# A change to a kernel

A Trainium2 kernel in raw Bass. Each change is traced through the code before it is run; then its result is given, and at the end why.

## The inputs

From the reference program:

~~~python
kernel_name = 'mk_conv_preact_d1_conv_nchw64_r2_aed84a'
~~~

The reference program's inputs, by name, type and shape:

~~~text
x: float32 [8, 32, 64, 64]
L0_conv_deconv_w: float32 [4, 32, 32, 3, 3]
L0_conv_deconv_b: float32 [4, 32]
L0_conv_off_w: float32 [4, 18, 32, 3, 3]
L0_conv_off_b: float32 [4, 18]
L0_conv_dcn_w: float32 [4, 32, 32, 3, 3]
L0_conv_dcn_b: float32 [4, 32]
L0_conv_fin_off_w: float32 [18, 64, 3, 3]
L0_conv_fin_off_b: float32 [18]
L0_conv_fin_dcn_w: float32 [32, 64, 3, 3]
L0_conv_fin_dcn_b: float32 [32]
~~~

## The kernel

This version passes the check below. Parts that the changes do not touch are left out, as marked.

~~~python
import concourse.bass as bass
import numpy as np
from concourse import mybir
from contextlib import ExitStack
ACT = mybir.ActivationFunctionType
ALU = mybir.AluOpType
AX = mybir.AxisListType
F32 = mybir.dt.float32
BF16 = mybir.dt.bfloat16
I32 = mybir.dt.int32
LAYERS = 4
GROUPS = 2
IMG = 4
CH = 32
SIDE = 64
TAPS = 9
PIX = SIDE * SIDE
XP = SIDE + 2
XSIZE = XP * XP
MARGIN = 6
HP = SIDE + 2 * MARGIN
HSIZE = HP * HP
BLK = 4
# ... lines 24 to 32 stand in the diff
    def __init__(self, kind, sources):
        self.kind, self.sources = kind, sources
        self.tiles = 1 if kind == 0 else 2
        self.margin = 3 if kind == 0 else MARGIN
        self.win = BLK + 2 * self.margin
        self.rows = self.win // self.tiles
        self.npos = self.rows * self.win
        self.cols = 32 if kind == 0 else 16
        self.px = BLK * self.cols
        self.chunks = PIX // self.px
        self.blocks = self.cols // BLK
# ... lines 44 to 63 left out
        self.slot = {use: n for n, use in enumerate(order)}
        self.after = {}
        for n in range(len(self.parts)):
            self.after.setdefault(min(2 + n, ngr - 3), []).append(n)
def build(nc, t):
    ctx = ExitStack()
    with ctx:
        def sb(name, shape, dt=F32):
# ... lines 72 to 77 stand in the diff
        A = sb("A", [128, 2, 36 * BIG])
        VT = sb("VT", [128, 16, 128])
        WIN = sb("WIN", [128, 4 * 256])
        AXY = sb("AXY", [128, 2, 3 * 512])
# ... lines 82 to 106 stand in the diff
        weights_loaded = sem("weights_loaded")
        x_loaded = [sem(f"x_loaded{g}") for g in range(GROUPS)]
        gn_step = sem("gn_step")
        gn_done = sem("gn_done")
        gn_root = sem("gn_root")
# ... lines 112 to 118 stand in the diff
        off_free = sem("off_free")
# ... lines 120 to 125 stand in the diff
        win_full = sem("win_full")
        ring_full = sem("ring_full")
        ring_free = sem("ring_free")
        clamp_done = sem("clamp_done")
        hats_full = sem("hats_full")
        smp_full = sem("smp_full")
# ... lines 132 to 138 stand in the diff
        def x_view(group, row, col, rows, cols):
            start = group * XSIZE + row * XP + col
            return X[:, bass.ds(start, rows * XP)].rearrange("p (r c) -> p r c", c=XP)[:, :, 0:cols]
        def h_view(source, row, col, rows, cols):
            start = source * HSIZE + (row + MARGIN) * HP + col + MARGIN
            return H[:, bass.ds(start, rows * HP)].rearrange("p (r c) -> p r c", c=HP)[:, :, 0:cols]
# ... lines 145 to 155 left out
        def wait_alone(eng, semaphore, value):
            eng.wait_ge(semaphore, value)
            eng.sem_inc(passed, 1)
# ... lines 159 to 179 left out
        def sampling(eng, bar_count, final, body, fallback, clears=False):
            barrier(eng, bar_count)
            kind = eng.value_load(FLAG[0:1, 0:1], min_val=0, max_val=2)
            sources = 2 if final else 1
# ... lines 184 to 198 left out
        def turns(sh):
            n = 2
            ngr = len(sh.groups)
            T = dict(window=0, transpose=1, keep=2)
# ... lines 203 to 214 left out
        def turn_base(T, c, p=None):
            per_chunk = WINDOWS * T["n"] + 5
            return c * per_chunk + (2 if p is None else 2 + p * T["n"]) + 1
        block = ctx.enter_context(nc.Block())
        @block.sync
        def _(sp):
            for g in range(GROUPS):
# ... lines 222 to 227 stand in the diff
                sp.wait_ge(gn_done, g + 1)
# ... lines 229 to 265 stand in the diff
                    if first:
                        stage(sh, 0, 0)
                        stage(sh, 1, 1)
                    elif not last:
                        sp.wait_ge(ring_full, (c - 1) * sh.uses + coord_last + 1)
                        stage(sh, c + 1, 1 - par)
                chunk_loop(sp, sh, body, lambda c: None)
            def fallback(sh):
                T = turns(sh)
# ... lines 275 to 282 stand in the diff
                                 gn_store[bass.ds(group, 1)].rearrange("a p (r c) -> p (a r) c", c=SIDE)).then_inc(final_loaded, 16)
                    sp.wait_ge(copied, 1)
# ... lines 285 to 298 stand in the diff
            else:
                wait_alone(eng, weights_loaded, 16 * N_LOADS * (layer + 1))
        @block.tensor
        def _(pe):
# ... lines 303 to 339 stand in the diff
            def sample(sh, source, first, par, tile_of):
                for w in range(4):
                    out = PS[:, w // 2, 144 * (w % 2):144 * (w % 2) + 144]
                    for n in range(sh.tiles):
                        a = A[0:sh.npos, par, n * 36 * sh.px:(n + 1) * 36 * sh.px].rearrange(
                            "p (k y x) -> p k y x", k=36, y=BLK)
                        for img in range(IMG):
                            q = slice(CH * img, CH * (img + 1))
                            mm = nc.tensor.matmul(
# ... lines 349 to 353 left out
            def deform(sh, slot):
                for s in range(sh.sources):
                    for k in range(TAPS):
                        rhs = smp_px(s, 0, sh.blocks).rearrange("p (w k a) -> p w k a", k=TAPS, a=BPIX)[:, :, k, :]
                        mm = nc.tensor.matmul(P[slot][:, 0, 0:sh.px], CW[:, s, 128 * k:128 * (k + 1)], rhs,
                                              start=s == 0 and k == 0, stop=s == sh.sources - 1 and k == TAPS - 1)
                return mm
            def transpose(sh, slot, i, n, column):
                return nc.tensor.transpose(P[slot][0:sh.npos, column // 4, 128 * (column % 4):128 * (column % 4) + 128],
                                           win_view(sh, i)[:, n * sh.npos:(n + 1) * sh.npos], IDENT[:, :])
            def body_of(sh):
                tile_of = lambda s, w, n: (s * sh.blocks + w) * sh.tiles + n
                def use(c, name, j=0):
                    n = sh.slot[name, j]
                    pe.wait_ge(ring_free, c * sh.uses + n + 1)
                    return n % 2
                def part(c, n, par):
                    pe.wait_ge(hats_full, (c + 1) * len(sh.groups))
# ... lines 372 to 378 stand in the diff
                            pe.wait_ge(smp_free, c * len(sh.parts) + 1)
                            slot = use(c, "deform")
                            deform(sh, slot).then_inc(ring_full, 1)
                        elif first and ("deform", 0) == sh.order[sh.slot["coord", j] - 1]:
# ... lines 383 to 389 stand in the diff
                    for j in range(sh.jobs):
                        pe.wait_ge(win_full, c * sh.jobs + j + 1)
                        slot = use(c, "window", j)
                        for i in range(4):
                            ws = i + (4 * (j % 2) if sh.kind == 0 else 0)
                            for n in range(sh.tiles):
                                mm = transpose(sh, slot, ws, n, i * sh.tiles + n)
                        mm.then_inc(ring_full, 1)
                def tail(c):
# ... lines 399 to 402 left out
                    deform(sh, 0).then_inc(ring_full, 1)
                chunk_loop(pe, sh, body, tail)
            def fallback(sh):
                T = turns(sh)
                def chunk(c, par):
                    coord_half[0] = par
                    with pe.Fori(0, WINDOWS) as p:
                        base = turn_base(T, c, p)
                        pe.wait_ge(turn, base + T["transpose"])
                        for s in range(sh.sources):
                            for n in range(sh.tiles):
                                mm = transpose(sh, 0, s, n, s * sh.tiles + n)
# ... lines 415 to 421 stand in the diff
                    pe.wait_ge(turn, turn_base(T, c, WINDOWS))
                    deform_sum(sh).then_inc(turn, 1)
                def deform_sum(sh):
                    for s in range(sh.sources):
                        for k in range(TAPS):
                            rhs = smp_px(s, 4, 4).rearrange("p (w k a) -> p w k a", k=TAPS, a=BPIX)[:, :, k, :]
                            mm = nc.tensor.matmul(P[0][:, 0, 0:sh.px], CW[:, s, 128 * k:128 * (k + 1)], rhs,
                                                  start=s == 0 and k == 0, stop=s == sh.sources - 1 and k == TAPS - 1)
                    return mm
                with pe.Fori(0, sh.chunks // 2) as pair:
                    chunk(2 * pair, 0)
                    chunk(2 * pair + 1, 1)
# ... lines 434 to 440 stand in the diff
                offset_conv(2 if final else 1)
                sampling(pe, bar_count, final, body_of, fallback)
            each_step(pe, layer_start, step)
# ... lines 444 to 450 stand in the diff
            def raster(sh, slot):
                return P[slot][:, 0, 0:sh.px].rearrange("p (w y x) -> p y w x", w=sh.blocks, y=BLK)
            def tmp_view(sh):
                return TMP[:, 0:sh.px].rearrange("p (y w x) -> p y w x", y=BLK, w=sh.blocks)
            def body_of(sh, final):
                ngr = len(sh.groups)
                def out_act(c, slot):
                    act.wait_ge(res_done, c + 1)
                    nc.scalar.activation(tmp_view(sh), raster(sh, slot), ACT.Identity if final else ACT.Relu,
                                         bias=BIAS[:, 1:2]).then_inc(ring_free, 1)
# ... lines 461 to 465 left out
                def body(c, par, first, last):
                    for j in range(ngr):
                        if ("deform", 0) == sh.order[sh.slot["coord", j] - 1]:
                            n = sh.slot["deform", 0]
                            act.wait_ge(ring_full, c * sh.uses + n + 1)
# ... lines 471 to 475 left out
                        act.wait_ge(ring_full, c * sh.uses + n + 1)
# ... lines 477 to 486 left out
                    for j in range(sh.jobs):
                        n = sh.slot["window", j]
                        act.wait_ge(ring_full, c * sh.uses + n + 1)
                        count = 4 * sh.tiles
                        vt = VT[0:sh.npos, j * count:(j + 1) * count, :]
                        src = P[n % 2][0:sh.npos, 0:sh.tiles, :].rearrange("p a (b c) -> p (a b) c", c=128)
                        nc.scalar.activation(vt, src, ACT.Copy).then_inc(ring_free, 1)
                def tail(c):
                    for n in range(len(sh.parts)):
                        read_part(c - 1, n)
                    act.wait_ge(ring_full, c * sh.uses + 1)
                    out_act(c - 1, 0)
                chunk_loop(act, sh, body, tail)
            def fallback_of(sh, final):
                T = turns(sh)
                with act.Fori(0, sh.chunks) as c:
                    with act.Fori(0, WINDOWS) as p:
                        base = turn_base(T, c, p)
                        wait_alone(act, turn, base + T["keep"])
                        count = sh.sources * sh.tiles
                        nc.scalar.activation(VT[:, 0:count, :], P[0][:, 0, 0:128 * count].rearrange(
                            "p (a b) -> p a b", b=128), ACT.Copy).then_inc(turn, 1)
                        for j in range(len(sh.groups)):
                            wait_alone(act, turn, base + T["abs", j])
# ... lines 511 to 519 stand in the diff
                                                 ACT.Copy).then_inc(turn, 1)
                    wait_alone(act, turn, turn_base(T, c, WINDOWS) + 1)
                    nc.scalar.activation(tmp_view(sh), raster(sh, 0), ACT.Identity if final else ACT.Relu,
# ... lines 523 to 531 stand in the diff
            each_step(act, layer_start, step)
# ... lines 533 to 544 stand in the diff
                    last = nc.vector.bn_stats(stats[:, i, :], A[:, g, 512 * i:512 * (i + 1)])
                last.then_inc(gn_step, 1)
                dve.wait_ge(gn_step, done + 1)
                nc.vector.bn_aggr(MX[:, 4 * g:4 * g + 2], stats).then_inc(gn_step, 1)
                dve.wait_ge(gn_step, done + 2)
                nc.vector.tensor_scalar_add(MX[:, 4 * g + 1:4 * g + 2], MX[:, 4 * g + 1:4 * g + 2], EPS).then_inc(gn_step, 1)
                dve.wait_ge(gn_root, g + 1)
                nc.vector.reciprocal(MX[:, 4 * g + 3:4 * g + 4], MX[:, 4 * g + 2:4 * g + 3]).then_inc(gn_step, 1)
                dve.wait_ge(gn_step, done + 4)
# ... lines 554 to 575 stand in the diff
                a = A[0:sh.npos, par, 0:sh.tiles * 36 * sh.px].rearrange("p (n a) -> p n a", n=sh.tiles)
                a = a[:, :, sh.starts[j] * sh.px:sh.starts[j] * sh.px + size]
                hx = buf[:, sh.tiles:sh.tiles + 1, 0:size]
                if sh.tiles > 1:
                    hx = hx.broadcast_to([sh.npos, sh.tiles, size])
                return nc.vector.tensor_tensor(a, buf[:, 0:sh.tiles, 0:size], hx, ALU.mult)
            def body_of(sh, layer, group, final):
                ngr = len(sh.groups)
                def body(c, par, first, last):
                    for j in range(ngr):
                        size = sh.groups[j] * sh.px
                        n = sh.slot["coord", j]
                        if not first and ("deform", 0) == sh.order[n - 1]:
                            dve.wait_ge(ring_free, c * sh.uses + n - 1 + 3)
                            residual(sh, layer, group, c - 1, final).then_inc(res_done, 1)
# ... lines 591 to 593 left out
                        nc.vector.tensor_scalar(buf[:, :, 0:size], buf[:, :, 0:size], 1.0, 1.0, ALU.min,
                                                ALU.subtract).then_inc(clamp_done, 1)
# ... lines 596 to 598 left out
                        product(sh, j, buf, par).then_inc(hats_full, 1)
                def tail(c):
                    dve.wait_ge(ring_free, c * sh.uses + 3)
                    residual(sh, layer, group, c - 1, final).then_inc(res_done, 1)
                chunk_loop(dve, sh, body, tail)
            def fallback_of(sh, layer, group, final):
                T = turns(sh)
                with dve.Fori(0, sh.chunks) as c:
                    dve.wait_ge(turn, turn_base(T, c) - 1)
                    for s in range(sh.sources):
                        mm = nc.vector.memset(smp_px(s, 4, 4), 0.0)
                    mm.then_inc(turn, 1)
                    with dve.Fori(0, WINDOWS) as p:
                        base = turn_base(T, c, p)
                        for j in range(len(sh.groups)):
                            size = sh.groups[j] * sh.px
                            buf = AXY[:, 0, 0:3 * sh.bank].rearrange("p (n a) -> p n a", n=3)
                            dve.wait_ge(turn, base + T["clamp", j])
                            nc.vector.tensor_scalar(buf[:, :, 0:size], buf[:, :, 0:size], 1.0, 1.0, ALU.min,
                                                    ALU.subtract).then_inc(turn, 1)
                            dve.wait_ge(turn, base + T["product", j])
                            product(sh, j, buf, 0).then_inc(turn, 1)
                        for s in range(sh.sources):
                            dve.wait_ge(turn, base + T["add", s])
                            nc.vector.tensor_tensor(smp_px(s, 4, 4), smp_px(s, 4, 4), smp_px(s, 0, 4),
                                                    ALU.add).then_inc(turn, 1)
                    dve.wait_ge(turn, turn_base(T, c, WINDOWS) + 2)
                    residual(sh, layer, group, c, final).then_inc(turn, 1)
# ... lines 627 to 656 stand in the diff
        @block.gpsimd
        def _(pool):
            nc.gpsimd.memset(H[:, :], 0.0)
            def body_of(sh):
                def body(c, par, first, last):
                    row, col = place(sh, c)
                    for j in range(sh.jobs):
                        back = 2 if sh.kind == 0 else 1
                        if j >= back:
                            pool.wait_ge(ring_full, c * sh.uses + sh.slot["window", j - back] + 1)
                        elif not first:
                            pool.wait_ge(ring_full, (c - 1) * sh.uses + sh.slot["window", sh.jobs + j - back] + 1)
# ... lines 669 to 676 left out
            def fallback(sh):
                T = turns(sh)
                with pool.Fori(0, sh.chunks) as c:
                    with pool.Fori(0, WINDOWS) as p:
                        pool.wait_ge(turn, turn_base(T, c, p) + T["window"])
                        for s in range(sh.sources):
                            cp = nc.gpsimd.tensor_copy(win_view(sh, s).rearrange("p (r c) -> p r c", c=sh.win),
# ... lines 684 to 704 stand in the diff
def _tables():
    npos = {0: 100, 1: 128}
    sel = np.zeros((128, 5, TAPS, 128), np.float32)
# ... lines 708 to 771 stand in the diff
        v = np.ascontiguousarray(v)
        feed[f"{name}_dram"] = v
        t[name] = nc.dram_tensor(f"{name}_dram", v.shape, mybir.dt.from_np(v.dtype), kind="ExternalInput").ap()
    t["out"] = nc.dram_tensor("out_dram", a["x"].shape, F32, kind="ExternalOutput").ap()
    build(nc, t)
    return run_bass_kernel_spmd(nc, [feed], core_ids=[0]).results[0]["out_dram"]
~~~

## The check

Each version is built for the chip and then run in the instruction-level simulator with its race detector on. The run must end, and the outputs must be finite and agree with the reference within bounds. A version can fail by a data race, a semaphore race, a deadlock, NaN or inf, wrong values, a read of memory that it has not written, or a refusal by the build. The simulator fills memory that was never written with NaN and refuses most reads of bytes that still belong to an earlier tile. The race detector takes semaphore waits and drains, with what follows from them, as order. Queue order serves between TensorE's matmuls and transposes, except in the row-tile case below; on another engine it does not order a compute instruction's write after an earlier compute instruction's read, whatever the distance. It also counts as data races, when nothing orders them, two engines on one PSUM bank and 32-partition quadrant, reads included; two matmuls from different row tiles of one tiling mode into one bank and quadrant; and two Pool instructions in which different Q7 cores both read or both write the same 16 partitions, the cores being counted from each operand's start partition. A wait on an engine's compute instruction covers its earlier compute instructions. Most reads of SBUF or PSUM bytes last written under another tensor's name are refused, padding included.

## Change 1, to the kernel above

~~~diff
--- before.py
+++ after.py
@@ -24,9 +24,13 @@
 BPIX = BLK * BLK
 BIG = 128
 NBIG = PIX // BIG
-SPLIT_ROWS = 3 * TAPS
-MAIN_ROWS = SPLIT_ROWS + 2
-FULL_ROWS = MAIN_ROWS + 1
+PARTS = 3
+OFFS = 2 * TAPS * IMG
+SPLIT_ROWS = PARTS * TAPS
+ROW_ONE, ROW_PIXEL, ROW_BLOCK = SPLIT_ROWS, SPLIT_ROWS + 1, SPLIT_ROWS + 2
+CONV_ROWS = 8
+CONVS = SIDE // CONV_ROWS
+CONV_PX = CONV_ROWS * SIDE
 EPS = 1e-5
 BOUND0, BOUND1 = 2.0, 5.0
 class Shape:
@@ -72,6 +76,7 @@
             return ctx.enter_context(nc.sbuf_tensor(name, shape, dt))
         def sem(name):
             return ctx.enter_context(nc.semaphore(name))
+        off_store = nc.dram_tensor("off_store", (2, PARTS, TAPS, IMG, PIX), BF16)
         gn_store = nc.dram_tensor("gn_store", (GROUPS, 128, PIX), F32)
         X = sb("X", [128, GROUPS * XSIZE + 8])
         H = sb("H", [128, 2 * HSIZE + 64])
@@ -82,25 +87,21 @@
         SMP0 = sb("SMP0", [128, 8 * 144])
         DW = sb("DW", [128, TAPS * 128])
         TMP = sb("TMP", [128, BIG])
-        OYX = sb("OYX", [128, NBIG * 2 * BIG], BF16)
-        OC = sb("OC", [2 * CH, 2, IMG * BIG], BF16)
-        FOFF = VT[:, 0:4, :].rearrange("p a b -> p (a b)").rearrange("p (n a) -> p n a", n=2)
-        RES1 = VT[:, 4:6, :].rearrange("p a b -> p (a b)")
-        HI = VT[:, 6, :].bitcast(BF16)
-        MID = VT[:, 7, :].bitcast(BF16)
-        OW = sb("OW", [128, 2, 2, TAPS * 128])
+        OC = sb("OC", [128, 2, IMG * BIG], BF16)
+        FOFF = sb("FOFF", [OFFS, 2, CONV_PX])
+        REST = sb("REST", [OFFS, CONV_PX])
+        PART = sb("PART", [OFFS, 2, PARTS, CONV_PX], BF16)
+        OW = sb("OW", [128, 2, TAPS * OFFS])
         CW = sb("CW", [128, 2, TAPS * 128])
         SEL = sb("SEL", [128, 5, TAPS * 128], BF16)
-        BASE = sb("BASE", [128, 2, BIG])
-        BIAS = sb("BIAS", [128, 4])
-        CONST = sb("CONST", [128, 8 + 4 + 2 * 16])
-        MX = sb("MX", [128, NBIG + 8])
+        BIAS = sb("BIAS", [128, 3])
+        CONST = sb("CONST", [128, 9])
+        MX = sb("MX", [128, CONVS + 4])
         FLAG = sb("FLAG", [128, 1], I32)
         IDENT = sb("IDENT", [128, 128])
         SMP = [SMP0, DW]
         P = [ctx.enter_context(nc.psum_tensor(f"P{i}", [128, 3, 512], F32)) for i in range(2)]
         PS = ctx.enter_context(nc.psum_tensor("PS", [128, 2, 512], F32))
-        M1, M2, MDATA = CONST[:, 0:1], CONST[:, 1:2], CONST[:, 2:3]
         bar = sem("bar")
         passed = sem("passed")
         loaded = sem("loaded")
@@ -112,7 +113,6 @@
         gn_stored = sem("gn_stored")
         final_loaded = sem("final_loaded")
         out_stored = sem("out_stored")
-        base_built = sem("base_built")
         conv_full = sem("conv_full")
         conv_free = sem("conv_free")
         off_full = sem("off_full")
@@ -120,6 +120,7 @@
         max_done = sem("max_done")
         split_step = sem("split_step")
         split_done = sem("split_done")
+        parts_stored = [sem(f"parts_stored{i}") for i in range(2)]
         flag_step = sem("flag_step")
         copied = sem("copied")
         oc_full = [sem(f"oc_full{i}") for i in range(2)]
@@ -132,7 +133,8 @@
         smp_free = sem("smp_free")
         res_done = sem("res_done")
         turn = sem("turn")
-        stepwise = [conv_full, conv_free, off_full, off_free, max_done, split_step, split_done, flag_step, copied,
+        stepwise = [conv_full, conv_free, off_full, off_free, max_done, split_step, split_done, *parts_stored, flag_step,
+                    copied,
                     *oc_full, win_full, ring_full, ring_free, clamp_done, hats_full, smp_full, smp_free, res_done, turn]
         credit = [(conv_free, 2), (off_free, 2), (max_done, 2), (split_done, 2), (ring_free, 2), (smp_full, 1),
                   (smp_free, 1), (res_done, 1), (turn, 1)]
@@ -222,6 +224,7 @@
                 src = t["x"][IMG * g:IMG * (g + 1)].rearrange("b c h w -> (b c) (h w)")
                 sp.dma_start(A[:, g, 0:PIX], src).then_inc(x_loaded[g], 16)
             sp.dma_start(SEL[:, :, :].rearrange("p a b -> p (a b)"), t["sel"]).then_inc(loaded, 16)
+            sp.dma_start(OC[:, :, :].rearrange("p a b -> p (a b)"), t["coords"]).then_inc(loaded, 16)
             sp.dma_start(CONST[:, :], t["consts"]).then_inc(loaded, 16)
             sp.dma_start(IDENT[:, :], t["ident"]).then_inc(loaded, 16)
             for g in range(GROUPS):
@@ -229,37 +232,35 @@
                 sp.dma_start(gn_store[g].rearrange("p (r c) -> p r c", c=SIDE),
                              x_view(g, 1, 1, SIDE, SIDE)).then_inc(gn_stored, 16)
             sp.wait_ge(gn_stored, 32)
-            def pick(weights, layer):
-                return weights[bass.ds(layer, 1)].rearrange("a c k o -> (a c) k o")
             def layer_start(layer, final):
-                sp.dma_start(BASE[:, :, :].rearrange("p a b -> p (a b)"), t["basec"]).then_inc(weights_loaded, 16)
-                if not final:
-                    for i in range(IMG):
-                        q = slice(CH * i, CH * (i + 1))
-                        d = DW[q, :].rearrange("p (k o) -> p k o", k=TAPS)[:, :, q]
-                        sp.dma_start(d, pick(t["dc_w"], layer)).then_inc(weights_loaded, 16)
-                        for yx in range(2):
-                            d = OW[q, 0, yx, :].rearrange("p (k o) -> p k o", k=TAPS)[:, :, q]
-                            sp.dma_start(d, pick(t["off_w"][:, yx], layer)).then_inc(weights_loaded, 16)
-                        d = CW[q, 0, :].rearrange("p (k o) -> p k o", k=TAPS)[:, :, q]
-                        sp.dma_start(d, pick(t["dcn_w"], layer)).then_inc(weights_loaded, 16)
-                    sp.dma_start(BIAS[:, :], t["bias"][bass.ds(layer, 1)].rearrange("a p c -> (a p) c")).then_inc(weights_loaded, 16)
+                def load(dst, src):
+                    sp.dma_start(dst, src).then_inc(weights_loaded, 16)
+                def pick(name):
+                    return t[name][bass.ds(layer, 1)].rearrange("a p c -> (a p) c")
+                load(BIAS[:, :], pick("bias"))
+                if final:
+                    for s in range(2):
+                        load(OW[:, s, :], t["fin_off_w"][s])
+                        load(CW[:, s, :], t["fin_dcn_w"][s])
                 else:
-                    for i in range(IMG):
-                        q = slice(CH * i, CH * (i + 1))
-                        for s in range(2):
-                            for yx in range(2):
-                                d = OW[q, s, yx, :].rearrange("p (k o) -> p k o", k=TAPS)[:, :, q]
-                                sp.dma_start(d, t["fin_off_w"][s, yx]).then_inc(weights_loaded, 16)
-                            d = CW[q, s, :].rearrange("p (k o) -> p k o", k=TAPS)[:, :, q]
-                            sp.dma_start(d, t["fin_dcn_w"][s]).then_inc(weights_loaded, 16)
-                    sp.dma_start(BIAS[:, :], t["bias"][LAYERS]).then_inc(weights_loaded, 16)
+                    load(DW[:, :], pick("dc_w"))
+                    load(OW[:, 0, :], pick("off_w"))
+                    load(CW[:, 0, :], pick("dcn_w"))
+            def store_parts():
+                for i in range(CONVS):
+                    sp.wait_ge(split_done, i + 1)
+                    for yx in range(2):
+                        rows = slice(OFFS // 2 * yx, OFFS // 2 * (yx + 1))
+                        dst = off_store[yx].rearrange("s k i x -> (k i) s x")[:, :, CONV_PX * i:CONV_PX * (i + 1)]
+                        sp.dma_start(dst, PART[rows, i % 2, :, :]).then_inc(parts_stored[i % 2], 16)
+                for par in range(2):
+                    sp.wait_ge(parts_stored[par], 16 * 2 * CONVS // 2)
             def stage(sh, c, par):
-                at = (c if sh.kind == 0 else c // 2) * 2 * BIG
-                for img in range(IMG):
-                    for yx in range(2):
-                        sp.dma_start(OC[CH * yx:CH * (yx + 1), par, BIG * img:BIG * (img + 1)],
-                                     OYX[CH * img:CH * (img + 1), bass.ds(at + BIG * yx, BIG)]).then_inc(oc_full[par], 16)
+                at = (c if sh.kind == 0 else c // 2) * BIG
+                for yx in range(2):
+                    src = off_store[yx].rearrange("s k i x -> (s k) i x")[:, :, bass.ds(at, BIG)]
+                    dst = OC[CH * yx:CH * yx + SPLIT_ROWS, par, :].rearrange("p (i x) -> p i x", i=IMG)
+                    sp.dma_start(dst, src).then_inc(oc_full[par], 16)
             def body_of(sh):
                 coord_last = sh.slot["coord", len(sh.groups) - 1]
                 def body(c, par, first, last):
@@ -275,8 +276,15 @@
                 with sp.Fori(0, sh.chunks) as c:
                     sp.wait_ge(turn, turn_base(T, c) - 2)
                     stage(sh, c, 0)
-                    sp.wait_ge(oc_full[0], 16 * 2 * IMG * (c + 1))
+                    for yx in range(2):
+                        row = CH * yx + ROW_BLOCK
+                        sp.dma_start(OC[row:row + 1, 0, :],
+                                     t["blocks"][yx:yx + 1, bass.ds(c // 2 * IMG * BIG, IMG * BIG)]).then_inc(oc_full[0], 16)
+                    sp.wait_ge(oc_full[0], 16 * 4 * (c + 1))
                     sp.sem_inc(turn, 1)
+                wait_alone(sp, turn, turn_base(T, sh.chunks) - 2)
+                sp.dma_start(OC[:, :, :].rearrange("p a b -> p (a b)"), t["coords"]).then_inc(oc_full[0], 16)
+                sp.wait_ge(oc_full[0], 16 * (4 * sh.chunks + 1))
             def step(layer, group, bar_count, final):
                 if final:
                     sp.dma_start(h_view(1, 0, 0, SIDE, SIDE),
@@ -285,14 +293,15 @@
                     sp.dma_start(X[:, bass.ds(group * XSIZE, PIX)],
                                  t["x"][bass.ds(group * IMG, IMG)].rearrange("b c h w -> (b c) (h w)")).then_inc(final_loaded, 16)
                     wait_alone(sp, final_loaded, 32 * group + 32)
+                store_parts()
                 sampling(sp, bar_count, final, body_of, fallback)
                 if final:
                     sp.dma_start(t["out"][bass.ds(group * IMG, IMG)].rearrange("b c h w -> (b c) (h w)"),
                                  X[:, bass.ds(group * XSIZE, PIX)]).then_inc(out_stored, 16)
             each_step(sp, layer_start, step)
             sp.wait_ge(out_stored, 16 * GROUPS)
-        N_LOADS = IMG * 4 + 2
-        N_FINAL_LOADS = IMG * 6 + 2
+        N_LOADS = 4
+        N_FINAL_LOADS = 5
         def wait_weights(eng, layer, final):
             if final:
                 eng.wait_ge(weights_loaded, 16 * (LAYERS * N_LOADS + N_FINAL_LOADS))
@@ -303,37 +312,33 @@
             def layer_start(layer, final):
                 wait_weights(pe, layer, final)
             def first_conv(group):
-                for i in range(SIDE // 8):
+                for i in range(CONVS):
                     pe.wait_ge(conv_free, i + 1)
                     for k in range(TAPS):
                         mm = nc.tensor.matmul(P[0][:, i % 2, :], DW[:, 128 * k:128 * (k + 1)],
-                                              x_view(group, i * 8 + k // 3, k % 3, 8, SIDE),
+                                              x_view(group, i * CONV_ROWS + k // 3, k % 3, CONV_ROWS, SIDE),
                                               start=k == 0, stop=k == TAPS - 1)
                     mm.then_inc(conv_full, 1)
             def offset_conv(sources):
-                with pe.Fori(0, SIDE // BLK) as strip:
-                    for par in range(2):
-                        pe.wait_ge(off_free, 2 * strip + par + 1)
-                        for yx in range(2):
-                            for s in range(sources):
-                                for k in range(TAPS):
-                                    mm = nc.tensor.matmul(
-                                        P[1][:, par, BIG * yx:BIG * (yx + 1)], OW[:, s, yx, 128 * k:128 * (k + 1)],
-                                        h_view(s, strip * BLK + k // 3 - 1, 32 * par + k % 3 - 1, BLK, 32),
-                                        start=s == 0 and k == 0, stop=s == sources - 1 and k == TAPS - 1)
-                        mm.then_inc(off_full, 1)
-            def coord(sh, j, slot, par, rows):
+                for i in range(CONVS):
+                    pe.wait_ge(off_free, i + 1)
+                    for s in range(sources):
+                        for k in range(TAPS):
+                            mm = nc.tensor.matmul(P[1][0:OFFS, i % 2, :], OW[:, s, OFFS * k:OFFS * (k + 1)],
+                                                  h_view(s, i * CONV_ROWS + k // 3 - 1, k % 3 - 1, CONV_ROWS, SIDE),
+                                                  start=s == 0 and k == 0, stop=s == sources - 1 and k == TAPS - 1)
+                    mm.then_inc(off_full, 1)
+            def coord(sh, j, slot, par):
                 for i in range(sh.groups[j]):
                     img, tap = divmod(sh.starts[j] + i, TAPS)
                     for n in range(sh.tiles + 1):
                         yx = 1 if n == sh.tiles else 0
-                        q = CH * yx
                         table = n if sh.kind == 0 else 2 + n
-                        off = OC[q:q + rows, par, BIG * img:BIG * (img + 1)]
+                        off = OC[:, par, BIG * img:BIG * (img + 1)]
                         if sh.kind:
                             off = off.rearrange("p (r h c) -> p h r c", r=BLK, h=2)[:, coord_half[0]]
                         mm = nc.tensor.matmul(P[slot][0:sh.npos, n, i * sh.px:(i + 1) * sh.px],
-                                              SEL[q:q + rows, table, 128 * tap:128 * tap + sh.npos],
+                                              SEL[:, table, 128 * tap:128 * tap + sh.npos],
                                               off, start=True, stop=True)
                 return mm
             coord_half = [0]
@@ -372,7 +377,7 @@
                     pe.wait_ge(smp_free, c * len(sh.parts) + n + 1)
                     sample(sh, *sh.parts[n], par, tile_of).then_inc(smp_full, 1)
                 def body(c, par, first, last):
-                    pe.wait_ge(oc_full[par], 16 * 2 * IMG * (c // 2 + 1))
+                    pe.wait_ge(oc_full[par], 16 * 2 * (c // 2 + 1))
                     coord_half[0] = par
                     for j in range(len(sh.groups)):
                         if not first and ("deform", 0) == sh.order[sh.slot["coord", j] - 1]:
@@ -383,7 +388,7 @@
                             use(c, "deform")
                             pe.drain().then_inc(ring_full, 1)
                         slot = use(c, "coord", j)
-                        coord(sh, j, slot, par, MAIN_ROWS).then_inc(ring_full, 1)
+                        coord(sh, j, slot, par).then_inc(ring_full, 1)
                         if not first:
                             for n in sh.after.get(j, []):
                                 part(c - 1, n, 1 - par)
@@ -415,7 +420,7 @@
                         mm.then_inc(turn, 1)
                         for j in range(len(sh.groups)):
                             pe.wait_ge(turn, base + T["coord", j])
-                            coord(sh, j, 0, 0, FULL_ROWS).then_inc(turn, 1)
+                            coord(sh, j, 0, 0).then_inc(turn, 1)
                         for s in range(sh.sources):
                             pe.wait_ge(turn, base + T["sample", s])
                             sample(sh, s, 0, 0, lambda s, w, n: s * sh.tiles + n).then_inc(turn, 1)
@@ -434,7 +439,7 @@
             def step(layer, group, bar_count, final):
                 if not final:
                     first_conv(group)
-                    pe.wait_ge(conv_free, 8 + 2)
+                    pe.wait_ge(conv_free, CONVS + 2)
                 else:
                     pe.wait_ge(copied, 1)
                     wait_alone(pe, final_loaded, 32 * group + 32)
@@ -444,7 +449,7 @@
         @block.scalar
         def _(act):
             for g in range(GROUPS):
-                act.wait_ge(gn_step, 4 + 4 * g + 3)
+                act.wait_ge(gn_step, 1 + 4 * g + 3)
                 nc.scalar.activation(MX[:, 4 * g + 2:4 * g + 3], MX[:, 4 * g + 1:4 * g + 2], ACT.Sqrt).then_inc(gn_root, 1)
             def layer_start(layer, final):
                 wait_weights(act, layer, final)
@@ -511,9 +516,9 @@
                             size = sh.groups[j] * sh.px
                             buf = AXY[:, 0, 0:3 * sh.bank].rearrange("p (n a) -> p n a", n=3)
                             nc.scalar.activation(buf[:, 0:2, 0:size], P[0][:, 0:2, 0:size], ACT.Abs,
-                                                 bias=CONST[:, bass.ds(8 + p // 4, 1)])
+                                                 bias=CONST[:, bass.ds(LAYERS + 1 + p // 4, 1)])
                             nc.scalar.activation(buf[:, 2, 0:size], P[0][:, 2, 0:size], ACT.Abs,
-                                                 bias=CONST[:, bass.ds(8 + p % 4, 1)]).then_inc(turn, 1)
+                                                 bias=CONST[:, bass.ds(LAYERS + 1 + p % 4, 1)]).then_inc(turn, 1)
                         for s in range(sh.sources):
                             wait_alone(act, turn, base + T["read", s])
                             nc.scalar.activation(smp_px(s, 0, 4).rearrange("p (a b) -> p a b", a=2), PS[:, :, 0:288],
@@ -523,9 +528,9 @@
                                          bias=BIAS[:, 1:2]).then_inc(turn, 1)
             def step(layer, group, bar_count, final):
                 if not final:
-                    for i in range(SIDE // 8):
+                    for i in range(CONVS):
                         act.wait_ge(conv_full, i + 1)
-                        nc.scalar.activation(h_view(0, i * 8, 0, 8, SIDE),
+                        nc.scalar.activation(h_view(0, i * CONV_ROWS, 0, CONV_ROWS, SIDE),
                                              P[0][:, i % 2, :].rearrange("p (r c) -> p r c", c=SIDE), ACT.Relu,
                                              bias=BIAS[:, 0:1]).then_inc(conv_free, 1)
                 sampling(act, bar_count, final, lambda sh: body_of(sh, final), lambda sh: fallback_of(sh, final))
@@ -533,12 +538,9 @@
         @block.vector
         def _(dve):
             nc.vector.memset(X[:, :], 0.0).then_inc(gn_step, 1)
-            nc.vector.memset(DW[:, :], 0.0).then_inc(gn_step, 1)
-            nc.vector.memset(OW[:, :, :, :], 0.0).then_inc(gn_step, 1)
-            nc.vector.memset(CW[:, :, :], 0.0).then_inc(gn_step, 1)
             stats = AXY[:, 0, 0:48].rearrange("p (a b) -> p a b", b=6)
             for g in range(GROUPS):
-                done = 4 + 4 * g
+                done = 1 + 4 * g
                 dve.wait_ge(x_loaded[g], 16)
                 dve.wait_ge(gn_step, done)
                 for i in range(8):
@@ -554,22 +556,18 @@
                 nc.vector.tensor_scalar(x_view(g, 1, 1, SIDE, SIDE), A[:, g, 0:PIX].rearrange("p (r c) -> p r c", c=SIDE),
                                         MX[:, 4 * g:4 * g + 1], MX[:, 4 * g + 3:4 * g + 4], ALU.subtract,
                                         ALU.mult).then_inc(gn_done, 1)
-            dve.wait_ge(loaded, 48)
+            dve.wait_ge(loaded, 64)
             def layer_start(layer, final):
                 wait_weights(dve, layer, final)
-                for yx in range(2):
-                    nc.vector.tensor_scalar(BASE[:, yx, :], BASE[:, yx, :], BIAS[:, 2 + yx:3 + yx], None,
-                                            ALU.add).then_inc(base_built, 1)
-                wait_alone(dve, base_built, 2 * layer + 2)
             def residual(sh, layer, group, c, final):
                 row, col = place(sh, c)
                 tmp = TMP[:, 0:sh.px].rearrange("p (r c) -> p r c", r=BLK)
                 if final:
                     dst = out_view(group, row, col, sh.cols)
-                    flag = CONST[:, 7:8]
+                    flag = CONST[:, LAYERS:LAYERS + 1]
                 else:
                     dst = x_view(group, row + 1, col + 1, BLK, sh.cols)
-                    flag = CONST[:, bass.ds(3 + layer, 1)]
+                    flag = CONST[:, bass.ds(layer, 1)]
                 return nc.vector.scalar_tensor_tensor(dst, dst, flag, tmp, ALU.mult, ALU.add)
             def product(sh, j, buf, par):
                 size = sh.groups[j] * sh.px
@@ -627,30 +625,29 @@
             def step(layer, group, bar_count, final):
                 if final:
                     nc.vector.tensor_copy(h_view(0, 0, 0, SIDE, SIDE), x_view(group, 1, 1, SIDE, SIDE)).then_inc(copied, 1)
-                with dve.Fori(0, SIDE // BLK) as strip:
-                    for par in range(2):
-                        c = 2 * strip + par
-                        dve.wait_ge(off_full, c + 1)
-                        dve.wait_ge(split_done, c + 1)
-                        dve.wait_ge(max_done, c + 1)
-                        for yx in range(2):
-                            where = CONST[:, bass.ds(12 + strip, 1)] if yx == 0 else CONST[:, 28 + par:29 + par]
-                            fo = nc.vector.scalar_tensor_tensor(FOFF[:, par, BIG * yx:BIG * (yx + 1)],
-                                                                P[1][:, par, BIG * yx:BIG * (yx + 1)], where,
-                                                                BASE[:, yx, :], ALU.add, ALU.add)
-                        fo.then_inc(off_free, 1)
-                        dve.wait_ge(off_free, c + 3)
-                        nc.vector.tensor_reduce(MX[:, bass.ds(c, 1)], FOFF[:, par, :], AX.X, ALU.max,
-                                                apply_absolute_value=True).then_inc(max_done, 1)
-                dve.wait_ge(max_done, NBIG + 2)
-                nc.vector.tensor_reduce(MX[:, NBIG:NBIG + 1], MX[:, 0:NBIG], AX.X, ALU.max).then_inc(flag_step, 1)
+                nc.vector.memset(MX[:, :], 0.0).then_inc(flag_step, 1)
                 dve.wait_ge(flag_step, 1)
-                nc.vector.tensor_scalar(MX[:, NBIG + 1:NBIG + 2], MX[:, NBIG:NBIG + 1], MDATA, None, ALU.mult).then_inc(flag_step, 1)
+                for i in range(CONVS):
+                    dve.wait_ge(off_full, i + 1)
+                    dve.wait_ge(split_done, i + 1)
+                    dve.wait_ge(max_done, i + 1)
+                    for strip in range(CONV_ROWS // BLK):
+                        src = P[1][0:OFFS, i % 2, 2 * BIG * strip:2 * BIG * (strip + 1)]
+                        dst = FOFF[:, i % 2, 2 * BIG * strip:2 * BIG * (strip + 1)]
+                        fo = nc.vector.tensor_scalar(dst.rearrange("p (h r c) -> p r h c", h=2, r=BLK),
+                                                     src.rearrange("p (r h c) -> p r h c", h=2, r=BLK),
+                                                     BIAS[0:OFFS, 2:3], None, ALU.add)
+                    fo.then_inc(off_free, 1)
+                    dve.wait_ge(off_free, i + 3)
+                    nc.vector.tensor_reduce(MX[0:OFFS, i:i + 1], FOFF[:, i % 2, :], AX.X, ALU.max,
+                                            apply_absolute_value=True).then_inc(max_done, 1)
+                dve.wait_ge(max_done, CONVS + 2)
+                nc.vector.tensor_reduce(MX[:, CONVS:CONVS + 1], MX[:, 0:CONVS], AX.X, ALU.max).then_inc(flag_step, 1)
                 dve.wait_ge(flag_step, 3)
-                nc.vector.tensor_scalar(MX[:, NBIG + 3:NBIG + 4], MX[:, NBIG + 2:NBIG + 3], BOUND0, None, ALU.is_ge).then_inc(flag_step, 1)
-                nc.vector.tensor_scalar(MX[:, NBIG + 4:NBIG + 5], MX[:, NBIG + 2:NBIG + 3], BOUND1, None, ALU.is_ge).then_inc(flag_step, 1)
+                nc.vector.tensor_scalar(MX[:, CONVS + 2:CONVS + 3], MX[:, CONVS + 1:CONVS + 2], BOUND0, None, ALU.is_ge).then_inc(flag_step, 1)
+                nc.vector.tensor_scalar(MX[:, CONVS + 3:CONVS + 4], MX[:, CONVS + 1:CONVS + 2], BOUND1, None, ALU.is_ge).then_inc(flag_step, 1)
                 dve.wait_ge(flag_step, 5)
-                nc.vector.tensor_tensor(FLAG[:, :], MX[:, NBIG + 3:NBIG + 4], MX[:, NBIG + 4:NBIG + 5], ALU.add).then_inc(flag_step, 1)
+                nc.vector.tensor_tensor(FLAG[:, :], MX[:, CONVS + 2:CONVS + 3], MX[:, CONVS + 3:CONVS + 4], ALU.add).then_inc(flag_step, 1)
                 sampling(dve, bar_count, final, lambda sh: body_of(sh, layer, group, final),
                          lambda sh: fallback_of(sh, layer, group, final))
             each_step(dve, layer_start, step)
@@ -684,21 +681,21 @@
                                                        h_view(s, (p // 4) * 16, (p % 4) * 16, sh.win, sh.win))
                         cp.then_inc(turn, 1)
             def step(layer, group, bar_count, final):
-                with pool.Fori(0, SIDE // BLK) as strip:
-                    for par in range(2):
-                        c = 2 * strip + par
-                        wait_alone(pool, off_free, c + 3)
-                        nc.gpsimd.tensor_scalar(HI[:, :], FOFF[:, par, :], M1, None, ALU.mult).then_inc(split_step, 1)
-                        pool.wait_ge(split_step, 3 * c + 1)
-                        nc.gpsimd.tensor_tensor(RES1[:, :], FOFF[:, par, :], HI[:, :], ALU.subtract).then_inc(split_step, 1)
-                        wait_alone(pool, split_step, 3 * c + 2)
-                        nc.gpsimd.tensor_scalar(MID[:, :], RES1[:, :], M2, None, ALU.mult).then_inc(split_step, 1)
-                        pool.wait_ge(split_step, 3 * c + 3)
-                        nc.gpsimd.tensor_tensor(OYX[:, bass.ds(c * 2 * BIG, 2 * BIG)], RES1[:, :], MID[:, :],
-                                                ALU.subtract).then_inc(split_done, 1)
-                        pool.wait_ge(split_done, c + 3)
+                for i in range(CONVS):
+                    foff, part = FOFF[:, i % 2, :], PART[:, i % 2]
+                    pool.wait_ge(off_free, i + 3)
+                    if i >= 2:
+                        pool.wait_ge(parts_stored[i % 2], 16 * 2 * (i // 2))
+                    nc.gpsimd.tensor_copy(part[:, 0, :], foff).then_inc(split_step, 1)
+                    pool.wait_ge(split_step, 3 * i + 1)
+                    nc.gpsimd.tensor_tensor(REST[:, :], foff, part[:, 0, :], ALU.subtract).then_inc(split_step, 1)
+                    pool.wait_ge(split_step, 3 * i + 2)
+                    nc.gpsimd.tensor_copy(part[:, 1, :], REST[:, :]).then_inc(split_step, 1)
+                    pool.wait_ge(split_step, 3 * i + 3)
+                    nc.gpsimd.tensor_tensor(part[:, 2, :], REST[:, :], part[:, 1, :], ALU.subtract).then_inc(split_done, 1)
+                    pool.wait_ge(split_done, i + 3)
                 pool.wait_ge(flag_step, 2)
-                nc.gpsimd.partition_all_reduce(MX[:, NBIG + 2:NBIG + 3], MX[:, NBIG + 1:NBIG + 2], 128,
+                nc.gpsimd.partition_all_reduce(MX[:, CONVS + 1:CONVS + 2], MX[:, CONVS:CONVS + 1], 128,
                                                bass.bass_isa.ReduceOp.max).then_inc(flag_step, 1)
                 sampling(pool, bar_count, final, body_of, fallback, clears=True)
             each_step(pool, lambda layer, final: None, step, clears=True)
@@ -708,64 +705,66 @@
     tables = [(0, 0, 0), (0, 1, 0), (1, 0, 0), (1, 0, 1), (1, 1, 0)]
     for n, (kind, yx, tile) in enumerate(tables):
         win, rows, margin = (10, 10, 3) if kind == 0 else (16, 8, 6)
-        for q in range(0, 128, 32):
-            for k in range(TAPS):
-                for s in range(3):
-                    sel[q + s * TAPS + k, n, k, :] = 1.0
-                pos = np.arange(npos[kind])
-                at = pos % win if yx else pos // win + rows * tile
-                shift = (k % 3 if yx else k // 3) - 1
-                sel[q + SPLIT_ROWS, n, k, :npos[kind]] = shift + margin - at
-                sel[q + SPLIT_ROWS + 1, n, k, :] = 1.0
-                sel[q + SPLIT_ROWS + 2, n, k, :] = 1.0
-    base = np.zeros((128, 2, BLK, 32), np.float32)
-    consts = np.zeros((128, 44), np.float32)
-    for q in range(0, 128, 32):
-        consts[q + TAPS:q + SPLIT_ROWS, 0] = 1.0
-        consts[q + 2 * TAPS:q + SPLIT_ROWS, 1] = 1.0
-        consts[q:q + SPLIT_ROWS, 2] = 1.0
-        base[q + SPLIT_ROWS] = 1.0
-        base[q + SPLIT_ROWS + 1, 0] = np.arange(BLK)[:, None]
-        base[q + SPLIT_ROWS + 1, 1] = np.arange(32)[None, :] % BLK
-        base[q + SPLIT_ROWS + 2, 1] = np.arange(32)[None, :] // BLK * BLK
-        consts[q + SPLIT_ROWS + 2, 12:28] = np.arange(16) * BLK
-        consts[q + SPLIT_ROWS + 2, 28:30] = [0.0, 32.0]
-    consts[:, 3:8] = [0.0, 1.0, 1.0, 0.0, 1.0]
-    consts[:, 8:12] = -6.0 - 16.0 * np.arange(4)
-    return sel, base.reshape(128, 2 * BIG), consts, np.eye(128, dtype=np.float32)
+        q = CH * yx
+        for k in range(TAPS):
+            for s in range(PARTS):
+                sel[q + s * TAPS + k, n, k, :] = 1.0
+            pos = np.arange(npos[kind])
+            at = pos % win if yx else pos // win + rows * tile
+            shift = (k % 3 if yx else k // 3) - 1
+            sel[q + ROW_ONE, n, k, :npos[kind]] = shift + margin - at
+            sel[q + ROW_PIXEL, n, k, :] = 1.0
+            sel[q + ROW_BLOCK, n, k, :] = 1.0
+    pixels = np.arange(BIG)
+    coords = np.zeros((128, 2, IMG, BIG), np.float32)
+    for yx in range(2):
+        coords[CH * yx + ROW_ONE] = 1.0
+        coords[CH * yx + ROW_PIXEL] = pixels % BLK if yx else pixels // 32
+    blocks = np.zeros((2, NBIG, IMG, BIG), np.float32)
+    for c in range(NBIG):
+        blocks[0, c] = c // 2 * BLK
+        blocks[1, c] = c % 2 * 32 + pixels % 32 // BLK * BLK
+    consts = np.zeros((128, 9), np.float32)
+    consts[:, 0:5] = [0.0, 1.0, 1.0, 0.0, 1.0]
+    consts[:, 5:9] = -6.0 - 16.0 * np.arange(4)
+    return dict(sel=sel.reshape(128, -1), coords=coords.reshape(128, -1), blocks=blocks.reshape(2, -1)), consts
 def kernel(**inputs):
     import concourse.bacc as bacc
     import ml_dtypes
     from concourse.bass_utils import run_bass_kernel_spmd
     a = {k.replace("L0_conv_", ""): np.asarray(v) for k, v in inputs.items()}
     L = LAYERS
-    def off_layout(w):
-        lead = w.shape[:-4]
-        w = w.reshape(*lead, TAPS, 2, w.shape[-3], TAPS)
-        w = np.moveaxis(w, [-4, -3, -2, -1], [-1, -4, -3, -2])
-        return np.concatenate([w, w, w, np.zeros(w.shape[:-1] + (5,), w.dtype)], axis=-1)
-    def off_bias(b):
-        b = b.reshape(TAPS, 2).T
-        b = np.concatenate([b, b, b, np.zeros((2, 5), b.dtype)], axis=-1)
-        return np.concatenate([b] * 4, axis=-1)
-    dc = a["deconv_w"][:, :, :, ::-1, ::-1].reshape(L, CH, CH, TAPS).transpose(0, 1, 3, 2)
-    dcn = a["dcn_w"].reshape(L, CH, CH, TAPS).transpose(0, 2, 3, 1)
-    fin_off = off_layout(a["fin_off_w"])
-    fin_off = fin_off.reshape(2, 2, CH, TAPS, 32).transpose(1, 0, 2, 3, 4)
-    fin_dcn = a["fin_dcn_w"].reshape(CH, 2, CH, TAPS).transpose(1, 2, 3, 0)
-    bias = np.zeros((L + 1, 128, 4), np.float32)
+    def diagonal(w):
+        full = np.zeros((IMG, CH, TAPS, IMG, CH), w.dtype)
+        for i in range(IMG):
+            full[i, :, :, i] = w
+        return full.reshape(128, TAPS * 128)
+    def diagonal_off(w):
+        w = w.reshape(TAPS, 2, CH, TAPS)
+        full = np.zeros((IMG, CH, TAPS, 2, TAPS, IMG), w.dtype)
+        for i in range(IMG):
+            full[i, :, :, :, :, i] = w.transpose(2, 3, 1, 0)
+        return full.reshape(128, TAPS * OFFS)
+    dc = np.stack([diagonal(w[:, :, ::-1, ::-1].reshape(CH, CH, TAPS).transpose(0, 2, 1)) for w in a["deconv_w"]])
+    dcn = np.stack([diagonal(w.reshape(CH, CH, TAPS).transpose(1, 2, 0)) for w in a["dcn_w"]])
+    off = np.stack([diagonal_off(w.reshape(2 * TAPS, CH, TAPS)) for w in a["off_w"]])
+    fin_off, fin_dcn = a["fin_off_w"], a["fin_dcn_w"]
+    fin_off = np.stack([diagonal_off(fin_off[:, CH * s:CH * (s + 1)].reshape(2 * TAPS, CH, TAPS)) for s in range(2)])
+    fin_dcn = np.stack([diagonal(fin_dcn[:, CH * s:CH * (s + 1)].reshape(CH, CH, TAPS).transpose(1, 2, 0))
+                        for s in range(2)])
+    bias = np.zeros((L + 1, 128, 3), np.float32)
     for l in range(L + 1):
         dcn_b = a["dcn_b"][l] if l < L else a["fin_dcn_b"]
         off_b = a["off_b"][l] if l < L else a["fin_off_b"]
         if l < L:
-            bias[l, :, 0] = np.concatenate([a["deconv_b"][l]] * IMG)
-        bias[l, :, 1] = np.concatenate([dcn_b] * IMG)
-        bias[l, :, 2:4] = off_bias(off_b).T
-    sel, base, consts, ident = _tables()
-    arrays = {
-        "x": a["x"], "dc_w": dc, "off_w": off_layout(a["off_w"]), "dcn_w": dcn, "fin_off_w": fin_off, "fin_dcn_w": fin_dcn,
-        "bias": bias, "sel": sel.reshape(128, -1).astype(ml_dtypes.bfloat16), "basec": base, "consts": consts, "ident": ident,
-    }
+            bias[l, :, 0] = np.tile(a["deconv_b"][l], IMG)
+        bias[l, :, 1] = np.tile(dcn_b, IMG)
+        bias[l, :OFFS, 2] = np.repeat(off_b.reshape(TAPS, 2).T.reshape(-1), IMG)
+    tables, consts = _tables()
+    arrays = {"x": a["x"], "dc_w": dc, "off_w": off, "dcn_w": dcn, "fin_off_w": fin_off, "fin_dcn_w": fin_dcn, "bias": bias,
+              "consts": consts, "ident": np.eye(128, dtype=np.float32)}
+    for name, table in tables.items():
+        arrays[name] = table.astype(ml_dtypes.bfloat16)
     nc = bacc.Bacc("TRN2", target_bir_lowering=False, num_devices=1)
     feed, t = {}, {}
     for name, v in arrays.items():
~~~

### Trace

1. The diff, hunk by hunk.
- Constants: OFFS = 72, CONVS = 8, CONV_PX = 512, rows 27, 28 and 29 of each OC group.
- Buffers: `off_store` in DRAM; OC grows to 128 partitions; FOFF, REST and PART get their own names; OW, CONST, MX and BIAS are reshaped; OYX and BASE go.
- Semaphores: `base_built` goes; `parts_stored` (two) joins `stepwise`; `credit` is unchanged.
- SP: `coords` load, dense weight loads, `store_parts`, a new `stage`, block rows in the fallback.
- PE: offset convolution in 8 trips on P[1] banks 0 and 1; `coord` over all 128 rows.
- ACT: column indices of CONST, a `gn_step` base of 1.
- DVE: memsets removed, MX memset, bias add into FOFF, maxima.
- Pool: three-part split into PART.
- Host: tables and block-diagonal weights.

2. Weight loads. A normal layer issues bias, DW, OW and CW, which is 4 = `N_LOADS`. The final layer issues 1 + 2 × 2 = 5 = `N_FINAL_LOADS`. The start loads SEL, OC, CONST and IDENT give 4 × 16 = 64, which matches `dve.wait_ge(loaded, 64)`. The zero off-diagonals that the removed memsets supplied now come from `diagonal` and `diagonal_off`, which fill whole tensors. The counts close.

3. `gn_step`. One memset now precedes the groups, so group g starts at 1 + 4g. The statistics bring +1, aggregation +2, EPS +3, reciprocal +4. ACT waits `1 + 4 * g + 3`, after EPS, and DVE's reads continue from there. Group 1 starts at 5, the value after group 0's reciprocal. This closes.

4. Offset convolution. Trip i writes `P[1][0:OFFS, i % 2, :]`: 72 partitions, 512 fp32, one bank. `pe.wait_ge(off_free, i + 1)` with credit 2 makes trip 2 wait for 3, which is DVE's read of trip 0; trip 7 waits for 8, the read of trip 5. Weight columns 72k to 72k+72 end at 648 = TAPS × OFFS. The last row reached by `h_view` lies inside 76 padded rows. No bank is overwritten early.

5. DVE's bias step. The source is split as (r h c) and the destination as (h r c), so each strip yields two 128-pixel chunks, the order that `stage` reads at `c * BIG`. FOFF's slot is guarded by `split_done` at i + 1 and `max_done` at i + 1. Both have credit 2, so trip 2 requires trip 0's split and maximum. `off_free` at i + 3 then proves that the bias add of trip i finished. The semaphore convention is therefore: i + 1 means slot free, i + 3 means item i finished.

6. MX memset. Might it overtake the normalisation's reads of MX on DVE? Layer 0's weights are issued by SP after its waits on `gn_done` for both groups, and DVE waits for all 64 counts in `layer_start`. That wait carries the order. Afterwards `flag_step` runs 1 (memset), 2 (maximum), 3 (Pool), 4 and 5 (thresholds), 6 (FLAG), agreeing with the waits at 1, 2, 3 and 5. Rows 72 to 127 hold zeros for the final reduction. The clearing lines between steps are left out.

7. Pool's split. Trip i waits `off_free` at i + 3, copies the high part, subtracts, and so on; `split_step` passes 3i + 1, 3i + 2, 3i + 3. The last instruction carries `.then_inc(split_done, 1)`, and Pool itself waits `split_done` at i + 3. The initial credit of 2 in `(split_done, 2)` accounts for that figure: after trip 0 the value is 3, after trip 7 it is 10.

8. `store_parts`. The line is `sp.wait_ge(split_done, i + 1)`, followed by a DMA out of `PART[rows, i % 2, :, :]`. Does the threshold prove that trip i wrote PART? By step 7 that needs i + 3. At i = 0 the threshold is 1 and at i = 1 it is 2, both met by the credit alone. At i = 2 the threshold 3 is met by Pool's trip 0. At i = 7 the threshold 8 is met by trip 5, not trip 7. SP thus runs two trips ahead of Pool throughout.

9. Could another wait close it? Before `store_parts`, a non-final SP step has only loads and no wait on `off_free`, `off_full` or `split_step`. The inner `parts_stored` waits stand after the loop. Pool waits on `parts_stored` only from i = 2, so the write `nc.gpsimd.tensor_copy(part[:, 0, :], foff)` of trips 0 and 1 is unordered with SP's first reads in both directions. At trip 2, Pool's wait on 32 is met by the early store of item 0, and the store of item 2, released at `split_done` 3, can read while Pool rewrites slot 0. The Trainium skill's page on DMA says that a dependent transfer must wait on the producer's semaphore; no such wait exists here.

10. Consequence of the early read. In the first step PART has no earlier writer, so items 0 and 1 copy unfilled bytes into `off_store`, and `stage` would carry them to OC. The same pair is an unordered read and write of PART, which the detector counts.

11. Remaining places. `parts_stored` ends at 16 × 2 × 4 = 128 per parity, matching the closing waits. `stage` issues two DMAs, 32 per chunk, as PE expects; the fallback issues four, 64 per chunk, plus one restoring `coords`. OC's 128 rows are all written by the first `coords` load, and SEL's other rows are zero, so the wider `coord` contraction is sound.

12. Weighing. The fault of steps 8 and 9 holds on every schedule, because the credit satisfies the first two waits. It appears as an unordered access between SP's DMA and Pool's write of PART; a report of never-written bytes is the rival form, and wrong offsets would follow later. The forecast is a data race on PART.

Verdict before the run: it fails with a data race (chance of passing: 4 in 100).

### Result

The version read memory that it had not written, or went out of bounds.

~~~text
RuntimeError: Attempt to read data for sbuf tensor PART (id: 18) accessed memory that's uninitialized
~~~

## Trying a fix

Step 8 found it: `split_done` starts at credit 2, so thresholds 1 and 2 let SP store items 0 and 1 before Pool writes them. The message's PART is that DMA's source; 18 is only the tensor's id. The store needs item i finished, i + 3.

~~~diff
--- before.py
+++ after.py
@@ -249,5 +249,5 @@
             def store_parts():
                 for i in range(CONVS):
-                    sp.wait_ge(split_done, i + 1)
+                    sp.wait_ge(split_done, i + 3)
                     for yx in range(2):
                         rows = slice(OFFS // 2 * yx, OFFS // 2 * (yx + 1))
~~~

Pool's last instruction of trip i raises `split_done` to i + 3, so both stores now follow all three parts. The final threshold, 10, is reached. Pool's trip 2 waits for 32 on `parts_stored[0]`, which item 0 supplies without needing trip 2, so no cycle arises. The counts 128, 32 and 64 agree with the printed waits. What remains is a hidden second fault in later stages or in the left-out barrier and clearing lines. Chance of passing: 87 in 100.

The patched version passed the check.

The pass confirms that a threshold of i + 3 is enough for the check and that no second fault stops it; the patched version was not run on a chip. The patch cures the fault: SP now waits for work that Pool has done. It gives up only a run-ahead that was never valid, and the printed lines show no other place to mend.

## Why change 1 failed

The deciding rule is the code's own credit convention: with `(split_done, 2)` in `credit`, i + 1 means that a slot is free and i + 3 that item i is finished. A reader of the item needs the second figure. The lines that apply `credit` are left out, so the starting value of 2 is read from that list. Before the change SP read Pool's output `OYX` only in `stage`, inside `sampling`, which opens with `barrier(eng, bar_count)`; the new store runs ahead of that barrier.

A chip would be harmed too: the Trainium skill's page "Trainium Architecture — The Big Picture" says the engines run in parallel and synchronize only through semaphores, and without a wait on Pool's work for the stored item, stale parts could reach `off_store` and the sampling coordinates (not run).

The trace in hindsight. Steps 8 to 10 found the cause; step 12 misjudged its first symptom. It ranked a data race on `PART` above a report of never-written bytes, assuming without a check that the detector would speak first. The code pointed the other way: `PART = sb("PART", ...)` is new, nothing fills it before Pool's split, and Pool must first wait through PE and DVE, while SP's first store waits for nothing beyond the credit. Step 10 already said that unfilled bytes would be copied.

Step 8's last sentence overstates: the thresholds let SP run up to two items ahead of Pool, but do not make it do so. Step 9 is right that no wait orders a store behind the Pool trip that writes its item, but its trip 2 account is a later overlap that the run likely never reached. It also stretches its source: the DMA page's rule is about a DMA that reads what an earlier DMA wrote, while the producer here is Pool. Step 6 holds for the normalisation, which runs once before the first step; it does not examine the memset of `MX` in later steps against the reads of the step before.

To carry over. When a new consumer needs item i finished, no other wait orders its read, and its semaphore starts with credit, add that credit to its threshold. If the buffer is also new, the first waits are met by credit alone and the producer still has waits ahead of it, a report of an unwritten read in the first trip may come before any race report.
